# A change to a kernel

A Trainium2 kernel in Tile for eight cores. Each change is traced through the code before it is run; then its result is given, and at the end why.

## The inputs

From the reference program:

~~~python
kernel_name = 'mk_prb_d2_jaxref_r8_865e07'
~~~

The reference program's inputs, by name, type and shape, before any split over the cores:

~~~text
L0_attn_x: bfloat16 [4, 1024, 128]
L0_attn_Wq: bfloat16 [128, 128]
L0_attn_Wk: bfloat16 [128, 128]
L0_attn_Wv: bfloat16 [128, 128]
L0_attn_Wo: bfloat16 [128, 128]
L0_attn_q_scale: bfloat16 [16]
L0_attn_k_scale: bfloat16 [16]
L0_ffn_router_w: bfloat16 [128, 8]
L0_ffn_router_b: bfloat16 [8]
L0_ffn_w1: bfloat16 [8, 128, 512]
L0_ffn_b1: bfloat16 [8, 512]
L0_ffn_w2: bfloat16 [8, 512, 128]
L0_ffn_b2: bfloat16 [8, 128]
L1_attn_ln_g: bfloat16 [128]
L1_attn_ln_b: bfloat16 [128]
L1_attn_W_in: bfloat16 [128, 640]
L1_attn_b_in: bfloat16 [640]
L1_attn_W_out: bfloat16 [256, 128]
L1_attn_b_out: bfloat16 [128]
L1_attn_gamma_q: bfloat16 [128]
L1_attn_beta_q: bfloat16 [128]
L1_attn_gamma_k: bfloat16 [128]
L1_attn_beta_k: bfloat16 [128]
L1_ffn_phi: bfloat16 [128, 64, 32]
L1_ffn_W: bfloat16 [64, 128, 128]
L1_ffn_b: bfloat16 [64, 128]
~~~

## The kernel

This version passes the check below. Parts that the changes do not touch are left out, as marked.

~~~python
from contextlib import ExitStack
import numpy as np
import ml_dtypes
import concourse.bass as bass
import concourse.tile as tile
from concourse import mybir
BF = mybir.dt.bfloat16
F32 = mybir.dt.float32
I32 = mybir.dt.int32
U32 = mybir.dt.uint32
OP = mybir.AluOpType
AF = mybir.ActivationFunctionType
AX = mybir.AxisListType
ET = mybir.EngineType
G8 = [list(range(8))]
# ... lines 16 to 87 left out
def kernel(tc, ins, outs):
# ... lines 89 to 91 left out
    par = pid % 2
    bat = pid // 2
# ... lines 94 to 98 left out
    with ExitStack() as ctx:
        W = ctx.enter_context(tc.sbuf_pool(name="W", bufs=1))
        sm = ctx.enter_context(tc.sbuf_pool(name="sm", bufs=1))
        eps5 = W.tile([128, 1], F32, name="eps5")
# ... lines 103 to 112 left out
        ident = cA[:, 0:128]
# ... lines 114 to 146 left out
        ones1 = W.tile([128, 128], BF, name="ones1")
# ... lines 148 to 153 left out
        bout = W.tile([128, 128], BF, name="bout")
        binv = W.tile([1, 256], BF, name="binv")
        phi = W.tile([128, 2048], BF, name="phi")
# ... lines 157 to 173 left out
        kT = W.tile([128, 1024], BF, name="kT")
# ... lines 175 to 181 left out
        gT = W.tile([8, 512], BF, name="gT")
# ... lines 183 to 195 left out
        def squares(src, i):
            sq = W.tile([128, 4, 128], BF, name=f"sq{i}")
            nc.vector.tensor_tensor(sq[:], src, src, OP.mult)
            nc.vector.tensor_reduce(ssq[:, 64 * i : 64 * i + 64], sq[:].rearrange("p a (h e) -> p (a h) e", e=8), AX.X, OP.add)
        def scaled(eng, src, dst, i):
            eng.tensor_tensor(
                dst.rearrange("p t (h e) -> p t h e", e=8),
                src.rearrange("p t (h e) -> p t h e", e=8),
                fac[:, 64 * i : 64 * i + 64].rearrange("p (t h) -> p t h", h=16).unsqueeze(3).broadcast_to([128, 4, 16, 8]),
                OP.mult,
            )
        def values(half):
            for s in range(4):
                c0 = 16 * (s % 2)
                nc.gpsimd.tensor_copy(
# ... lines 211 to 221 stand in the diff
            else:
                (nc.vector if eng == "v" else nc.gpsimd).tensor_scalar(qTm[:, h, :], qT[:], cF[:, h : h + 1], None, OP.mult)
        def router_a():
            for t in range(4):
                nc.vector.max(m8[:, t, :], lg[:, t, :])
# ... lines 227 to 229 left out
            nc.vector.tensor_tensor(lg[:], lg[:], m8[:, :, 0:1].broadcast_to([128, 4, 8]), OP.subtract)
            nc.scalar.activation(lg[:], lg[:], AF.Exp)
        def router_b():
            for j in range(2):
                nc.vector.tensor_tensor(
                    kp[:, j, :, :],
                    cF[:, 16:24].unsqueeze(1).broadcast_to([128, 4, 8]),
                    ixf[:, :, j : j + 1].broadcast_to([128, 4, 8]),
                    OP.is_equal,
                )
            nc.vector.tensor_tensor(kp[:, 0], kp[:, 0], kp[:, 1], OP.add)
            nc.vector.tensor_tensor(lg[:], lg[:], kp[:, 0], OP.mult)
            nc.vector.tensor_reduce(gs[:], lg[:], AX.X, OP.add)
        def router_c():
            nc.vector.reciprocal(gs[:], gs[:])
            nc.vector.tensor_tensor(gate[:], lg[:], gs[:].unsqueeze(2).broadcast_to([128, 4, 8]), OP.mult)
# ... lines 246 to 254 left out
        with tc.psum_pool(name="ps0", bufs=1) as ps0:
            nc.scalar.preload_act_table_set("natural_log_exp_and_others")
            wps = ps0.tile([128, 512], BF, name="wps")
            for j in range(4):
                nc.tensor.transpose(wps[:, j * 128 : j * 128 + 128], wraw[:, j, :], ident)
# ... lines 260 to 320 left out
            for i in range(3):
                nc.tensor.transpose(mps[:, i, :], m3b[:, i, :], ident)
            qps = ps0.tile([128, 512], BF, name="wps")
            for t in range(4):
                nc.tensor.transpose(qps[:, t * 128 : t * 128 + 128], q2[:, t, :], ident)
# ... lines 326 to 328 left out
            keys(ps0, "pps", 0)
            qmask(0)
            qmask(8)
            m16 = sm.tile([16, 3], F32, name="m16")
            nc.vector.tensor_reduce(m16[:], mps[:], AX.X, OP.max)
            nc.vector.tensor_tensor(m16[:, 1:2], m16[:, 1:2], m16[:, 2:3], OP.max)
            okh = sm.tile([16, 1], BF, name="okh")
            nc.vector.tensor_scalar(okh[:], m16[:, 1:2], m16[:, 0:1], ULIM, OP.mult, OP.is_le)
            okp = ps0.tile([128, 1], F32, name="qp")
            nc.tensor.matmul(okp[:], ones1[0:16, :], okh[:], start=True, stop=True)
            qmask(4, "a")
            qmask(12, "a")
            nc.vector.tensor_copy(mask[:].rearrange("p (a f) -> p a f", a=2), cA[:, 128:256].rearrange("p (a f) -> p a f", a=2)[:, bass.ds(par, 1), :].broadcast_to([128, 2, 64]))
            nc.vector.tensor_scalar(nshift[:], okp[:], 15.5, -1e30, OP.is_lt, OP.mult)
            nc.vector.tensor_scalar(nshift[:], nshift[:], -SHIFT, None, OP.add)
# ... lines 344 to 351 left out
        for s in range(4):
            pairs.append((1, [(s, 4, 0, 256), (s, 7, 256, 64), (s, 5, 320, 192)], [(0, 64), (256, 128)]))
        pairs.append((1, [(s, 6, 128 * s, 128) for s in range(4)], "quad"))
        for s in range(4):
# ... lines 356 to 362 stand in the diff
                psA = c2.enter_context(tc.psum_pool(name="psA", bufs=1))
                hp = c2.enter_context(tc.sbuf_pool(name="hp", bufs=3))
                pp = c2.enter_context(tc.sbuf_pool(name="pp", bufs=5))
                if safe:
# ... lines 367 to 370 left out
                    nc.vector.tensor_copy(amask[:].rearrange("p (a f) -> p a f", a=1), cS[:, 0:128].rearrange("p (a f) -> p a f", a=2)[:, bass.ds(par, 1), :])
                    tmask = sp_.tile([128, 256], BF, name="tmask")
                    nc.vector.tensor_copy(tmask[:].rearrange("p (a f) -> p a f", a=1), cS[:, 128:640].rearrange("p (a f) -> p a f", a=2)[:, bass.ds(par, 1), :])
                    mrow = sp_.tile([128, 4, 16], BF, name="mrow")
                    for t in range(4):
                        for h in range(16):
                            S = psS.tile([128, 2, 512], F32, name="S")
                            nk = 256 * (t + 1)
                            for b in range((nk + 511) // 512):
                                n = min(512, nk - 512 * b)
                                last = 512 * b + n == nk
                                nc.tensor.matmul(
                                    S[:, b, 0:n], qTm[:, h, 128 * t : 128 * t + 128], kT[:, 512 * b : 512 * b + n],
                                    start=True, stop=not last, skip_group_check=True,
                                )
                                if last:
                                    nc.tensor.matmul(S[:, b, n - 256 : n], ident, tmask[:], start=False, stop=True, skip_group_check=True)
                            mx = hp.tile([128, 1], F32, name="mx")
                            nc.vector.tensor_reduce(mx[:], S[:].rearrange("p b f -> p (b f)")[:, 0:nk], AX.X, OP.max)
                            nc.vector.tensor_scalar(mrow[:, t, h : h + 1], mx[:], -1.0, None, OP.mult)
                    nm = sp_.tile([16, 512], BF, name="nm")
                    mp = psA.tile([16, 512], BF, name="h")
                    for t in range(4):
                        nc.tensor.transpose(mp[:, 128 * t : 128 * t + 128], mrow[:, t, :], ident)
                    nc.vector.tensor_copy(nm[:], mp[:])
# ... lines 396 to 401 left out
                def scores(pr, jp):
                    half, segs, diag = pr
                    end = 256 * (half + 1)
                    S = psS.tile([128, 2, 512], F32, name="S")
                    P = pp.tile([128, 2, 512], BF, name="P")
# ... lines 407 to 427 left out
                def masks(diag, P, eng=None):
                    if diag == "quad":
                        for b in range(2):
                            v = P[:, b, :].rearrange("p (s f) -> p s f", s=4)[:, :, 0:64]
                            nc.vector.tensor_tensor(v, v, mask[:, 0:64].unsqueeze(1).broadcast_to([128, 4, 64]), OP.mult)
                    else:
                        for o, n in diag:
                            v = P[:, :, o : o + n]
                            (nc.gpsimd if eng and not o else nc.vector).tensor_tensor(v, v, mask[:, 0:n].unsqueeze(1).broadcast_to([128, 2, n]), OP.mult)
                def pv(pr, Ps):
# ... lines 438 to 440 left out
                    for s, kb, off, n in segs:
                        for j in range(4):
                            st = (half, j) not in started
                            started.add((half, j))
                            nc.tensor.matmul(
                                ND[half][32 * j : 32 * j + 32, s // 2, 256 - n : 256],
                                vz[:, kb, s, 32 * j : 32 * j + 32], Ps[j % 2][:, j // 2, off : off + n],
                                start=st, stop=False, tile_position=(0, 32 * j), skip_group_check=True,
# ... lines 449 to 451 left out
                def moe_h(m):
                    e, c = m // 4, m % 4
                    hps = psA.tile([128, 512], F32, name=hname())
                    nc.tensor.matmul(hps[:], w1[:, e, c * 128 : c * 128 + 128], xno[:], start=True, stop=True)
                    hs[m] = hp.tile([128, 512], BF, name="hsb")
                    nc.vector.tensor_scalar(hs[m][:], hps[:], prm[:, m : m + 1], 0.0, OP.add, OP.max)
                def moe_y(m):
                    e, c = m // 4, m % 4
                    if c == 0:
                        ypt[0] = psA.tile([128, 4, 128], F32, name="y")
                    y = ypt[0]
                    for t in range(4):
                        nc.tensor.matmul(y[:, t, :], hs[m][:, 128 * t : 128 * t + 128], w2[:, e, c, :], start=(c == 0 and t == 0), stop=(c == 3), skip_group_check=True)
                    if c == 3:
                        ge = gate[:, :, e : e + 1].broadcast_to([128, 4, 128])
                        if e == 7:
                            for t in range(4):
                                nc.vector.scalar_tensor_tensor(xm[:, t, :], y[:, t, :], gate[:, t, 7:8], xm[:, t, :], OP.mult, OP.add)
                        else:
                            tmp = hp.tile([128, 4, 128], F32, name="ytmp")
                            nc.vector.tensor_tensor(tmp[:], y[:], ge, OP.mult)
                            if e == 0:
                                nc.gpsimd.tensor_tensor(
                                    xm[:].rearrange("r t (o d) -> r t o d", o=1),
                                    tmp[:].rearrange("r t (o d) -> r t o d", o=1),
                                    x_sb[:, :, bass.ds(par, 1), :],
                                    OP.add,
                                )
                            else:
                                nc.gpsimd.tensor_tensor(xm[:], xm[:], tmp[:], OP.add)
                mq = [0]
                def moe_unit():
                    m = mq[0]
# ... lines 485 to 493 stand in the diff
                    nd[half] = sm.tile([128, 2, 256], BF, name=f"nd{half}")
                    nc.scalar.copy(nd[half][:], ND[half][:])
                def norm_b(half):
                    if not half:
                        both = psA.tile([128, 2, 256], F32, name="h")
                        dn[half] = [both[:, 0, :], both[:, 1, :]]
                    else:
                        dn[half] = [psA.tile([128, 256], F32, name=n)[:] for n in ("y", "h")]
                    for i in (1, 0):
                        for x in range(2):
                            nc.tensor.matmul(
                                dn[half][i], cB[:, (2 * i + x) * 128 : (2 * i + x) * 128 + 128], nd[half][:, x, :],
                                start=(x == 0 and (i == 1 or half == 1)), stop=True, skip_group_check=True,
                            )
                    dc[half] = sm.tile([128, 256], F32, name=f"dc{half}")
                    nc.vector.tensor_scalar(dc[half][:], dn[half][1], DLO, DHI, OP.max, OP.min)
                    rl[half] = sm.tile([128, 256], F32, name=f"rl{half}")
                    nc.scalar.activation(rl[half][:], dc[half][:], AF.Ln, scale=LNS)
                    nc.scalar.activation(rl[half][:], rl[half][:], AF.Exp, scale=-1.0)
                def norm_c(half):
                    nc.vector.scalar_tensor_tensor(attnT[:, 256 * half : 256 * half + 256], dn[half][0], LNS, rl[half][:], OP.mult, OP.mult)
                def norm_d(half):
                    g1 = sm.tile([128, 256], BF, name=f"g1{half}")
                    nc.vector.tensor_scalar(g1[:], dc[half][:], DLO * 2, None, OP.is_gt)
                    nc.vector.scalar_tensor_tensor(g1[:], dc[half][:], DHI / 2, g1[:], OP.is_lt, OP.mult)
                    nc.vector.tensor_reduce(gsm[:, half : half + 1], g1[:], AX.X, OP.min)
                if not safe:
                    moe_unit()
                prev = None
                last = None
                for i, pr in enumerate(pairs):
                    Ps = []
                    for jp in range(2):
                        slot = 2 * i + jp
                        hn[1] = slot
                        Ps.append(scores(pr, jp))
                        if slot == 13:
                            norm_b(0)
                        elif slot == 14:
                            norm_c(0)
                        elif slot == 15:
                            pass
                        else:
# ... lines 537 to 543 stand in the diff
                                    qmask(h, e)
                            if slot == 0:
                                router_a()
                            if slot == 1:
                                router_b()
                            if slot == 2:
                                router_c()
                            if slot == 5:
                                keys(psA, hname(), 1)
                            if slot == 7:
# ... lines 554 to 564 stand in the diff
                                nc.gpsimd.tensor_copy(phio[:], phi[:, bass.ds(pid * 256, 256)])
                    if prev is not None:
                        pv(*prev)
                    prev = (pr, Ps)
                    if i == 5:
                        norm_a(0)
                    if i == 7 and not safe:
                        norm_d(0)
                while mq[0] <= 32 and not safe:
                    moe_unit()
                wo = {}
                def out_mm(half):
                    wo[half] = psA.tile([128, 2, 256], F32, name=f"ND{half}")
                    for u in range(2):
                        t = 2 * half + u
                        nc.tensor.matmul(wo[half][:, u, 0:128], gT[:, 128 * t : 128 * t + 128], b2[:], start=(u == 0), stop=False, skip_group_check=True)
                    for u in range(2):
                        t = 2 * half + u
                        nc.tensor.matmul(wo[half][:, u, 0:128], attnT[:, 128 * t : 128 * t + 128], wT[:, 384:512], start=False, stop=True, skip_group_check=True)
                mv = {}
                def out_add(half):
                    hs = slice(2 * half, 2 * half + 2)
                    nc.vector.tensor_tensor(x1[:, hs, :], xm[:, hs, :], wo[half][:, :, 0:128], OP.add)
                    st = sm.tile([128, 2, 6], F32, name=f"l1{half}_s")
                    for u in range(2):
                        nc.vector.bn_stats(st[:, u, :], x1[:, 2 * half + u, :])
                    mv[half] = st
# ... lines 592 to 611 stand in the diff
                pv(*prev)
                norm_a(1)
# ... lines 614 to 654 stand in the diff
                    return XA[t // 2][:, R, 256 + 128 * (t % 2) : 384 + 128 * (t % 2)]
                EB = TW.tile([128, 16, 512], BF, name="EB")
                fin = TW.tile([128, 4, 128], F32, name="fin")
                osb = [TW.tile([128, 2, 128], BF, name=f"osb{h}") for h in range(2)]
                psE = ct.enter_context(tc.psum_pool(name="psE", bufs=2))
                psL = ct.enter_context(tc.psum_pool(name="psL", bufs=1))
                psG = ct.enter_context(tc.psum_pool(name="psG", bufs=1))
                gcount = [0]
                def gname():
                    gcount[0] += 1
                    return f"g{gcount[0] % 2}"
                dp = ct.enter_context(tc.sbuf_pool(name="dp", bufs=4))
# ... lines 667 to 675 stand in the diff
                        for u in range(2):
                            S = psE.tile([128, 2, 512], F32, name="E")
                            for b in range(2):
                                o = 1024 * u + 512 * b
                                nc.tensor.matmul(S[:, b, :], XP[t // 2][:, 128 * (t % 2) : 128 * (t % 2) + 128], phi[:, o : o + 512], start=True, stop=True)
                            nc.vector.tensor_reduce(mm[:, u : u + 1], S[:].rearrange("p b f -> p (b f)"), AX.X, OP.max)
                        mr = dp.tile([128, 1], F32, name="mr")
                        nc.vector.tensor_tensor(mr[:], mm[:, 0:1], mm[:, 1:2], OP.max)
                        mb = dp.tile([128, 1], BF, name="mb")
# ... lines 685 to 698 stand in the diff
                    S = psE.tile([128, 4, 256], F32, name="E")
                    for b in range(4):
                        nc.tensor.matmul(S[:, b, :], xt(2 * b + p, t), phio[:], start=(b % 2 == 0), stop=True, skip_group_check=True)
                    E = dp.tile([128, 4, 256], BF, name="EA")
                    if safe:
                        SS = gp.tile([128, 4, 256], F32, name="SS")
                        nc.vector.tensor_copy(SS[:], S[:])
                        m2 = gp.tile([128, 2, 256], F32, name="m2")
                        nc.vector.tensor_tensor(m2[:], SS[:, 0:2, :], SS[:, 2:4, :], OP.max)
                        m1 = gp.tile([128, 256], F32, name="m1")
                        nc.vector.tensor_tensor(m1[:], m2[:, 0, :], m2[:, 1, :], OP.max)
                        nc.vector.tensor_tensor(SS[:], SS[:], m1[:].unsqueeze(1).broadcast_to([128, 4, 256]), OP.subtract)
                        nc.scalar.activation(E[:], SS[:], AF.Exp)
                    else:
                        nc.scalar.activation(E[:], S[:], AF.Exp)
                    Es[mt] = E
                def ea_sum(mt):
                    s1 = psG.tile([128, 256], F32, name=gname())
                    for b in range(4):
                        nc.tensor.matmul(s1[:], ident, Es[mt][:, b, :], start=(b == 0), stop=(b == 3))
                    r1 = dp.tile([128, 256], BF, name="r1")
                    l1 = dp.tile([128, 256], F32, name="l1")
                    nc.scalar.activation(l1[:], s1[:], AF.Ln)
                    nc.scalar.activation(r1[:], l1[:], AF.Exp, scale=-1.0)
                    Dms[mt] = dp.tile([128, 4, 256], BF, name="Dm")
                    nc.vector.tensor_tensor(Dms[mt][:], Es[mt][:], r1[:].unsqueeze(1).broadcast_to([128, 4, 256]), OP.mult)
                sl = [psL.tile([128, 2, 256], F32, name=f"sl{i}") for i in range(2)]
                def ea_slots(mt):
                    p, t = (mt // 2) % 2, 2 * (mt // 4) + mt % 2
                    for b in range(4):
                        nc.tensor.matmul(
                            sl[b // 2][:, b % 2, :], xk(2 * b + p, t), Dms[mt][:, b, :],
                            start=(mt == 0 and b % 2 == 0), stop=(mt == 7), skip_group_check=True,
                        )
                xo = gp.tile([128, 4, 128], BF, name="xo")
                xs = [XP[t // 2][:, 256 + 128 * (t % 2) : 384 + 128 * (t % 2)] for t in range(4)] + [xo[:, t, :] for t in range(4)]
                st2 = gp.tile([128, 8, 6], F32, name="st2")
                rs2 = gp.tile([128, 8], F32, name="rs2")
                wg = gp.tile([128, 640], BF, name="wg")
                lnb = gp.tile([128, 1], BF, name="lnb")
                bcol = gp.tile([128, 3], F32, name="bcol")
                bv = gp.tile([1, 256], BF, name="bv")
                gqs = gp.tile([128, 2], F32, name="gqs")
                xn2 = gp.tile([128, 8, 128], BF, name="xn2")
                xT2 = gp.tile([128, 1024], BF, name="xT2")
                kTg = gp.tile([128, 1024], BF, name="kTg")
# ... lines 745 to 758 stand in the diff
                    for t in range(4 * g, 4 * g + 4):
                        nc.vector.bn_stats(st2[:, t, :], xs[t])
                    mvs[g] = ln_finish(nc, gp, st2[:, 4 * g : 4 * g + 4, :], 4, f"l2{g}", 0.0)
                def g_rs(g):
                    r = rs2[:, 4 * g : 4 * g + 4]
                    nc.scalar.activation(r, mvs[g][1][:], AF.Ln, bias=eps5[:])
                    nc.scalar.activation(r, r, AF.Exp, scale=-0.5)
                def g_norm(g):
                    for t in range(4 * g, 4 * g + 4):
                        u = t - 4 * g
                        nc.vector.tensor_scalar(xn2[:, t, :], xs[t], mvs[g][0][:, u : u + 1], rs2[:, t : t + 1], OP.subtract, OP.mult)
                def g_trans(g):
                    xT2p = psG.tile([128, 512], BF, name=gname())
# ... lines 772 to 781 stand in the diff
                nc.vector.tensor_scalar(gqs[:], prm[:, 39:41], 1.0 / 1024, None, OP.mult)
                for k in range(8):
                    ea_logits(k)
                    if k > 0:
                        ea_sum(k - 1)
                    if k > 2:
# ... lines 788 to 794 stand in the diff
                        nc.vector.tensor_tensor(bcol[:, 0:2], bps[:, 0:2], prm[:, 32:34], OP.add)
                        nc.vector.tensor_tensor(bcol[:, 2:3], bps[:, 2:3], prm[:, 36:37], OP.add)
                    if k == 2:
                        bvp = psG.tile([1, 256], F32, name=gname())
                        nc.tensor.matmul(bvp[:], lnb[:], win[:, 256:512], start=True, stop=True)
                        nc.vector.tensor_tensor(bv[:], bvp[:], binv[:], OP.add)
                    if k == 3:
                        g_stats(1)
                    if k == 4:
# ... lines 804 to 810 stand in the diff
                nc.scalar.preload_act_table_set("silu_and_others")
                def z_mm(h):
                    zp = psG.tile([128, 512], F32, name=gname())
                    nc.tensor.matmul(zp[:], wg[:, 512:640], xT2[:, h * 512 : h * 512 + 512], start=True, stop=True)
                    z = gp.tile([128, 512], BF, name=f"z{h}")
                    nc.scalar.activation(z[:], zp[:], AF.Silu, bias=bcol[:, 2:3])
                    return z
                def v_mm(g):
                    vp = psE.tile([128, 4, 256], F32, name="E")
                    for u in range(4):
                        k = 4 * g + u
                        nc.tensor.matmul(vp[:, u, :], ones1[0:1, :], bv[:], start=(u % 2 == 0), stop=False, skip_group_check=True)
                        nc.tensor.matmul(vp[:, u, :], xT2[:, k * 128 : k * 128 + 128], wg[:, 256:512], start=False, stop=True, skip_group_check=True)
                    nc.scalar.activation(vg[:, 4 * g : 4 * g + 4, :], vp[:], AF.Silu)
                def u_mm():
# ... lines 826 to 831 stand in the diff
                ea_slots(6)
                ea_slots(7)
                slT = TW.tile([128, 4, 256], BF, name="slT")
                nc.vector.tensor_copy(slT[:, 0:2, :], sl[0][:])
                nc.scalar.copy(slT[:, 2:4, :], sl[1][:])
                v_mm(0)
                yp = [psL.tile([128, 4, 128], F32, name=f"sl{i}") for i in range(2)]
                for i in range(2):
                    for n in range(8):
                        for b in range(2):
                            g = n % 4
                            nc.tensor.matmul(
                                yp[i][32 * g : 32 * g + 32, 2 * b + n // 4, :], slT[:, 2 * i + b, n * 32 : n * 32 + 32], fw[:, n, :],
                                start=(n < 4 and b == 0), stop=False, tile_position=(0, 32 * g), skip_group_check=True,
                            )
                for i in range(2):
                    for b in range(2):
                        for h in range(2):
                            nc.tensor.matmul(yp[i][:, 2 * b + h, :], cB[0:8, 512 + 128 * h : 640 + 128 * h], fbr[:], start=False, stop=True, skip_group_check=True)
# ... lines 851 to 860 stand in the diff
                nc.vector.tensor_copy(yv[:, 2:4, 1, :, 0:128], yv[:, 2:4, 0, :, 0:128])
                with tc.collective(replica_groups=G8, shared_outs=[yall[:]], sems=1) as cc:
                    (ry,) = cc.sems
                    i3 = cc.remote_dma_broadcast_einops(
# ... lines 865 to 886 stand in the diff
                            t = 2 * half + u
                            nc.tensor.matmul(
                                cps[half][:, u, 0:129], EB[:, c, t * 128 : t * 128 + 128],
# ... lines 890 to 907 stand in the diff
                    for h in range(2):
                        cq = slice(256 * q, 256 * q + 256)
                        nc.vector.tensor_tensor(gg[:, h, cq], op[h][:, cq], uT[:, h, cq], OP.mult)
                gws = {}
                def gw_mm(q):
                    gws[q] = psE.tile([128, 2, 128], F32, name="E")
                    for u in range(2):
# ... lines 915 to 922 stand in the diff
                comb(1, range(8, 16))
                rrec = gp.tile([128, 4], F32, name="rrec")
                every = [TW.tile([128, 2, 8, 128], BF, name=n) for n in ("XA0", "every1")]
                for half in range(2):
                    hs = slice(2 * half, 2 * half + 2)
                    nc.vector.tensor_tensor(fin[:, hs, :], x1[:, hs, :], gws[half][:], OP.add)
                    nc.vector.reciprocal(rrec[:, hs], cps[half][:, :, 128:129].rearrange("p u o -> p (u o)"))
                    for t in (2 * half, 2 * half + 1):
                        nc.vector.scalar_tensor_tensor(osb[half][:, t % 2, :], cps[half][:, t % 2, 0:128], rrec[:, t : t + 1], fin[:, t, :], OP.mult, OP.add)
                with tc.collective(replica_groups=G8, shared_outs=[every[0][:], every[1][:]], sems=2) as cc:
                    incs = [
                        cc.remote_dma_broadcast_einops(every[h][:], osb[h][:], remote_sem=cc.sems[h], repeat="R p t d -> S p t R d")
                        for h in range(2)
                    ]
                    for h in range(2):
                        cc.wait_inc(cc.sems[h], incs[h], acquire=[every[h][:]])
# ... lines 939 to 945 left out
                return gi
        attention(False)
        order.__exit__(None, None, None)
        gi = tail(False)
        cnt = nc.values_load(gi[0:1, 0:1], min_val=0, max_val=128)
# ... lines 951 to 955 left out
~~~

## The check

Each version is built for the chip and then run in the instruction-level simulator with its race detector on. The run must end, and the outputs must be finite and agree with the reference within bounds. A version can fail by a data race, a semaphore race, a deadlock, NaN or inf, wrong values, a read of memory that it has not written, or a refusal by the build. The simulator fills memory that was never written with NaN and refuses most reads of bytes that still belong to an earlier tile. Tile gives a tile its slot at its first write; tiles of one tag take their slots in the order in which the code first writes them, while other ready work may be reordered; a deadlock over slots is found when the kernel is built.

## Change 1, to the kernel above

~~~diff
--- before.py
+++ after.py
@@ -211,11 +211,14 @@
                     vz[:, 4 * half : 4 * half + 4, s, :].rearrange("p k (j c) -> p k j c", c=32)[:, :, :, c0 : c0 + 8],
                     kv[:, 4 * half : 4 * half + 4, 128:256].rearrange("p k (j c) -> p k j c", c=32)[:, :, :, 8 * s : 8 * s + 8],
                 )
-        def keys(pool, tag, half):
+        def keys(pool, tag, half, eng=None):
             kps = pool.tile([128, 512], BF, name=tag)
             for c in range(4):
                 nc.tensor.transpose(kps[:, c * 128 : c * 128 + 128], k2[:, 4 * half + c, :], ident)
-            nc.scalar.copy(kT[:, 512 * half : 512 * half + 512], kps[:])
+            if half:
+                nc.vector.tensor_copy(kT[:, 512:1024], kps[:])
+            else:
+                nc.scalar.copy(kT[:, 0:512], kps[:])
         def qmask(h, eng="v"):
             if eng == "a":
                 nc.scalar.activation(qTm[:, h, :], qT[:], AF.Copy, scale=cF[:, h : h + 1])
@@ -356,7 +359,20 @@
             pairs.append((1, [(s, 2, 0, 256), (s, 3, 256, 256)], []))
         gsm = W.tile([128, 8], F32, name="gsm")
         x1 = W.tile([128, 4, 128], F32, name="x1")
-        XP = [W.tile([128, 516], BF, name=f"XP{h}") for h in range(2)]
+        XP = [W.tile([128, 512], BF, name=f"XP{h}") for h in range(2)]
+        xps1 = {}
+        late = {}
+        def normalise(half, mu1, rs1, pool, name):
+            xps1[half] = pool.tile([128, 256], BF, name=name)
+            for u in range(2):
+                t = 2 * half + u
+                nc.vector.tensor_scalar(XP[half][:, 256 + 128 * u : 384 + 128 * u], x1[:, t, :], mu1[:, u : u + 1], rs1[:, u : u + 1], OP.subtract, OP.mult)
+                nc.tensor.transpose(xps1[half][:, u * 128 : u * 128 + 128], XP[half][:, 256 + 128 * u : 384 + 128 * u], ident)
+        def transposed(half, safe):
+            if safe:
+                nc.vector.tensor_copy(XP[half][:, 0:256], xps1[half][:])
+            else:
+                nc.vector.tensor_scalar(XP[half][:, 0:256], xps1[half][:], gsm[:, 2:3], None, OP.mult)
         def attention(safe):
             with ExitStack() as c2:
                 psS = c2.enter_context(tc.psum_pool(name="psS", bufs=2))
@@ -485,9 +501,11 @@
                     if safe or m > 32:
                         return
                     mq[0] += 1
+                    if m % 4 == 0 and m > 0:
+                        moe_y(m - 1)
                     if m < 32:
                         moe_h(m)
-                    if m > 0:
+                    if m % 4:
                         moe_y(m - 1)
                 nd, dn, rl, dc, g1 = {}, {}, {}, {}, {}
                 def norm_a(half):
@@ -537,7 +555,7 @@
                             moe_unit()
                         if not safe:
                             if last is not None:
-                                masks(*last, eng=slot > 5)
+                                masks(*last, eng=5 < slot < 10)
                             last = (pr[2], Ps[-1])
                             if i < 3:
                                 for h, e in {0: ((5, "a"), (13, "a")), 2: ((6, "a"),), 3: ((14, "a"),), 4: ((11, "v"),), 5: ((7, "v"), (15, "v"))}.get(slot, ()):
@@ -554,11 +572,11 @@
                                 bp2 = psA.tile([128, 64], BF, name=hname())
                                 nc.tensor.transpose(bp2[:], prow[:], ident[0:64, 0:64])
                                 nc.vector.tensor_copy(prm[:, 32:64], bp2[:, 32:64])
-                            if slot == 15:
+                            if slot == 17:
                                 gps = psA.tile([8, 512], BF, name=hname())
                                 for t in range(4):
                                     nc.tensor.transpose(gps[:, t * 128 : t * 128 + 128], gb[:, t, :], ident)
-                                nc.scalar.copy(gT[:], gps[:])
+                                nc.vector.tensor_copy(gT[:], gps[:])
                             if slot == 12:
                                 sqp = hp.tile([128, 2048], BF, name="sqp")
                                 nc.gpsimd.tensor_tensor(sqp[:], phi[:], phi[:], OP.mult)
@@ -592,20 +610,17 @@
                 def out_ln(half):
                     mu1, var1 = ln_finish(nc, sm, mv[half], 2, f"l1{half}", 0.0)
                     rs1 = sm.tile([128, 2], F32, name=f"rs1{half}")
+                    mv[half] = (mu1, rs1)
+                    if half:
+                        late["ln"] = (mu1, var1, rs1)
+                        late["norm_d"] = norm_d
+                        return
                     nc.scalar.activation(rs1[:], var1[:], AF.Ln, bias=eps5[:])
                     nc.scalar.activation(rs1[:], rs1[:], AF.Exp, scale=-0.5)
-                    mv[half] = (mu1, rs1)
-                def out_norm(half):
-                    mu1, rs1 = mv[half]
-                    xp1 = psA.tile([128, 256], BF, name="ND0")
-                    for u in range(2):
-                        t = 2 * half + u
-                        nc.vector.tensor_scalar(XP[half][:, 256 + 128 * u : 384 + 128 * u], x1[:, t, :], mu1[:, u : u + 1], rs1[:, u : u + 1], OP.subtract, OP.mult)
-                        nc.tensor.transpose(xp1[:, u * 128 : u * 128 + 128], XP[half][:, 256 + 128 * u : 384 + 128 * u], ident)
-                    if safe:
-                        nc.vector.tensor_copy(XP[half][:, 0:256], xp1[:])
-                    else:
-                        nc.vector.tensor_scalar(XP[half][:, 0:256], xp1[:], gsm[:, 2:3], None, OP.mult)
+                def out_norm_a(half):
+                    normalise(half, *mv[half], psA, "h" if half else "ND0")
+                def out_norm_b(half):
+                    transposed(half, safe)
                 out_mm(0)
                 if not safe:
                     masks(*last)
@@ -614,41 +629,29 @@
                 out_add(0)
                 norm_b(1)
                 if not safe:
-                    pbp = psA.tile([128, 16], F32, name="y")
+                    pbp = psA.tile([128, 16], F32, name="h")
                     for c in range(16):
                         nc.tensor.matmul(pbp[:, c : c + 1], sqp[:, 128 * c : 128 * c + 128], ones1[:, 0:1], start=(c == 0), stop=True, skip_group_check=True)
                 out_ln(0)
-                for half in range(2):
-                    nc.vector.memset(XP[half][:, 512:516], 1.0)
-                norm_c(1)
-                out_mm(1)
                 if not safe:
                     pg = sm.tile([128, 16], F32, name="pg")
                     nc.vector.tensor_scalar(pg[:], pbp[:], 12.0, None, OP.is_le)
                     pgm = sm.tile([128, 1], BF, name="pgm")
                     nc.vector.tensor_reduce(pgm[:], pg[:], AX.X, OP.min)
-                    pgc = psA.tile([128, 1], F32, name="y")
+                    pgc = psA.tile([128, 1], F32, name="h")
                     nc.tensor.matmul(pgc[:], ones1[:], pgm[:], start=True, stop=True)
-                out_add(1)
+                norm_c(1)
                 if not safe:
                     nc.vector.tensor_scalar(gsm[:, 2:3], pgc[:], 127.5, None, OP.is_gt)
-                out_norm(0)
+                out_mm(1)
+                out_norm_a(0)
+                out_add(1)
+                out_norm_b(0)
                 out_ln(1)
-                if not safe:
-                    norm_d(1)
-                    nc.vector.tensor_reduce(XP[1][:, 512:513], gsm[:, 0:3], AX.X, OP.min)
-                out_norm(1)
         def tail(safe):
             with ExitStack() as ct:
                 TW = ct.enter_context(tc.sbuf_pool(name="TW", bufs=1))
-                XA = [TW.tile([128, 8, 516], BF, name=f"XA{h}") for h in range(2)]
-                with tc.collective(replica_groups=G8, shared_outs=[XA[0][:], XA[1][:]], sems=2) as cc:
-                    incs = [
-                        cc.remote_dma_broadcast_einops(XA[h][:], XP[h][:], remote_sem=cc.sems[h], repeat="R p f -> S p R f")
-                        for h in range(2)
-                    ]
-                    for h in range(2):
-                        cc.wait_inc(cc.sems[h], incs[h], acquire=[XA[h][:]])
+                XA = [TW.tile([128, 8, 512], BF, name=f"XA{h}") for h in range(2)]
                 def xt(R, t):
                     return XA[t // 2][:, R, 128 * (t % 2) : 128 * (t % 2) + 128]
                 def xk(R, t):
@@ -667,9 +670,9 @@
                 gp = ct.enter_context(tc.sbuf_pool(name="gp", bufs=1))
                 order = tc.manual_schedule(engines={ET.PE, ET.Activation, ET.DVE})
                 order.__enter__()
-                if safe:
+                nm = TW.tile([1, 512], BF, name="nmB") if safe else None
+                def row_max():
                     nc.gpsimd.tensor_copy(phio[:], phi[:, bass.ds(pid * 256, 256)])
-                    nm = TW.tile([1, 512], BF, name="nmB")
                     nmp = psG.tile([1, 512], BF, name=gname())
                     for t in range(4):
                         mm = dp.tile([128, 2], F32, name="mm")
@@ -685,14 +688,14 @@
                         nc.vector.tensor_scalar(mb[:], mr[:], -1.0, None, OP.mult)
                         nc.tensor.transpose(nmp[:, 128 * t : 128 * t + 128], mb[:], ident)
                     nc.vector.tensor_copy(nm[:], nmp[:])
-                def eb(c):
-                    S = psE.tile([128, 2, 512], F32, name="E")
-                    for b in range(2):
-                        for h in range(2):
-                            nc.tensor.matmul(S[:, b, 256 * h : 256 * h + 256], phi[:, (2 * c + b) * 128 : (2 * c + b) * 128 + 128], XP[h][:, 0:256], start=(h == 0), stop=not safe, skip_group_check=True)
+                def eb(h, c):
+                    S = psE.tile([128, 4, 256], F32, name="E")
+                    for b in range(4):
+                        o = (4 * c + b) * 128
+                        nc.tensor.matmul(S[:, b, :], phi[:, o : o + 128], XP[h][:, 0:256], start=(b % 2 == 0), stop=not safe, skip_group_check=True)
                         if safe:
-                            nc.tensor.matmul(S[:, b, :], ones1[0:1, :], nm[:], start=False, stop=True, skip_group_check=True)
-                    nc.scalar.activation(EB[:, 2 * c : 2 * c + 2, :], S[:], AF.Exp)
+                            nc.tensor.matmul(S[:, b, :], ones1[0:1, :], nm[:, 256 * h : 256 * h + 256], start=False, stop=True, skip_group_check=True)
+                    nc.scalar.activation(EB[:, 4 * c : 4 * c + 4, 256 * h : 256 * h + 256], S[:], AF.Exp)
                 Es, Ss, Dms = {}, {}, {}
                 def ea_logits(mt):
                     p, t = (mt // 2) % 2, 2 * (mt // 4) + mt % 2
@@ -745,14 +748,9 @@
                 qTg = gp.tile([128, 512], BF, name="qTg")
                 vg = gp.tile([128, 8, 256], BF, name="vg")
                 uT = gp.tile([128, 2, 512], BF, name="uT")
-                for h in range(2):
-                    xw = XP[h][:, 256:512].rearrange("p (t d) -> p t d", t=2)
-                    xq = x1[:, 2 * h : 2 * h + 2, :]
-                    nc.gpsimd.tensor_tensor(xq, xq, xw, OP.add)
-                oth = bat * 2 + (1 - par)
-                for h in range(2):
-                    nc.gpsimd.tensor_copy(xo[:, 2 * h : 2 * h + 2, :].rearrange("p (o t) d -> p o (t d)", o=1), XA[h][:, bass.ds(oth, 1), 256:512])
-                nc.gpsimd.tensor_tensor(x1[:], x1[:], bout[:].unsqueeze(1).broadcast_to([128, 4, 128]), OP.add)
+                ysb = TW.tile([128, 4, 2, 260], BF, name="ysb")
+                yall = TW.tile([128, 8, 260], BF, name="yall")
+                yv = ysb[:].rearrange("p b u (h e) -> p b u h e", h=2)
                 gi = None
                 mvs = {}
                 def g_stats(g):
@@ -772,10 +770,36 @@
                     for t in range(4):
                         nc.tensor.transpose(xT2p[:, t * 128 : t * 128 + 128], xn2[:, 4 * g + t, :], ident)
                     nc.vector.tensor_copy(xT2[:, 512 * g : 512 * g + 512], xT2p[:])
-                eb(0)
+                mu1, var1, rs1 = late["ln"]
+                if not safe:
+                    eb(0, 0)
+                nc.scalar.activation(rs1[:], var1[:], AF.Ln, bias=eps5[:])
+                nc.scalar.activation(rs1[:], rs1[:], AF.Exp, scale=-0.5)
+                normalise(1, mu1, rs1, psG, gname())
+                transposed(1, safe)
+                with tc.collective(replica_groups=G8, shared_outs=[XA[0][:], XA[1][:]], sems=2) as cc:
+                    incs = [
+                        cc.remote_dma_broadcast_einops(XA[h][:], XP[h][:], remote_sem=cc.sems[h], repeat="R p f -> S p R f")
+                        for h in range(2)
+                    ]
+                    for h in range(2):
+                        cc.wait_inc(cc.sems[h], incs[h], acquire=[XA[h][:]])
+                for h in range(2):
+                    xw = XP[h][:, 256:512].rearrange("p (t d) -> p t d", t=2)
+                    xq = x1[:, 2 * h : 2 * h + 2, :]
+                    nc.gpsimd.tensor_tensor(xq, xq, xw, OP.add)
+                oth = bat * 2 + (1 - par)
+                for h in range(2):
+                    nc.gpsimd.tensor_copy(xo[:, 2 * h : 2 * h + 2, :].rearrange("p (o t) d -> p o (t d)", o=1), XA[h][:, bass.ds(oth, 1), 256:512])
+                nc.gpsimd.tensor_tensor(x1[:], x1[:], bout[:].unsqueeze(1).broadcast_to([128, 4, 128]), OP.add)
+                nc.gpsimd.memset(yv[:, :, :, :, 128:130], 1.0)
+                if safe:
+                    row_max()
+                    eb(0, 0)
                 g_stats(0)
+                eb(0, 1)
                 g_rs(0)
-                eb(1)
+                eb(0, 2)
                 g_norm(0)
                 nc.vector.tensor_scalar(wg[:], win[:], prm[:, 37:38], None, OP.mult)
                 nc.vector.tensor_copy(lnb[:], prm[:, 38:39])
@@ -788,7 +812,15 @@
                         ea_slots(k - 3)
                     if k == 0:
                         g_trans(0)
+                    if k == 6 and not safe:
+                        fl = sm.tile([128, 1], BF, name="fl")
+                        nc.vector.tensor_reduce(fl[:], gsm[:, 0:3], AX.X, OP.min)
+                        nc.vector.tensor_copy(
+                            ysb[:].rearrange("p b u (h e) -> p (b u h) e", h=2)[:, :, 129:130], fl[:].unsqueeze(1).broadcast_to([128, 16, 1])
+                        )
                     if k == 1:
+                        if not safe:
+                            late["norm_d"](1)
                         bps = psG.tile([128, 4], F32, name=gname())
                         for j, o in enumerate((0, 128, 512)):
                             nc.tensor.matmul(bps[:, j : j + 1], win[:, o : o + 128], lnb[:], start=(j == 0), stop=True, skip_group_check=True)
@@ -804,7 +836,7 @@
                         g_rs(1)
                     if k == 5:
                         g_norm(1)
-                    if k == 6:
+                    if k == 7:
                         g_trans(1)
                 ea_sum(7)
                 ea_slots(5)
@@ -826,6 +858,7 @@
                     up = psE.tile([128, 2, 512], F32, name="E")
                     for h in range(2):
                         nc.tensor.matmul(up[:, h, :], wg[:, h * 128 : h * 128 + 128], xT2[:, 0:512], start=True, stop=True)
+                    for h in range(2):
                         nc.scalar.activation(uT[:, h, :], up[:, h, :], AF.Silu, bias=bcol[:, h : h + 1])
                 z0 = z_mm(0)
                 z1 = z_mm(1)
@@ -851,10 +884,6 @@
                 nc.vector.tensor_scalar(kTg[:, 0:512], z0[:], prm[:, 41:42], prm[:, 42:43], OP.mult, OP.add)
                 nc.vector.tensor_scalar(qTg[:], z0[:], gqs[:, 0:1], gqs[:, 1:2], OP.mult, OP.add)
                 nc.vector.tensor_scalar(kTg[:, 512:1024], z1[:], prm[:, 41:42], prm[:, 42:43], OP.mult, OP.add)
-                ysb = TW.tile([128, 4, 2, 260], BF, name="ysb")
-                yall = TW.tile([128, 8, 260], BF, name="yall")
-                yv = ysb[:].rearrange("p b u (h e) -> p b u h e", h=2)
-                nc.gpsimd.memset(yv[:, :, :, :, 128:130], 1.0)
                 nc.vector.tensor_copy(yv[:, 0:2, 0, :, 0:128], yp[0][:].rearrange("p (b h) e -> p b h e", b=2))
                 nc.scalar.copy(yv[:, 2:4, 0, :, 0:128], yp[1][:].rearrange("p (b h) e -> p b h e", b=2))
                 nc.vector.tensor_copy(yv[:, 0:2, 1, :, 0:128], yv[:, 0:2, 0, :, 0:128])
@@ -865,22 +894,21 @@
                         yall[:], ysb[:].rearrange("p b u f -> p (b u) f"), remote_sem=ry, rearrange="R p S f -> S p R f"
                     )
                     cc.wait_inc(ry, i3, acquire=[yall[:]])
+                sps = {}
+                def sp_mm(k, name):
+                    sps[k] = psG.tile([128, 512], F32, name=name)
+                    nc.tensor.matmul(sps[k][:], kTg[:, k * 128 : k * 128 + 128], qTg[:], start=True, stop=True)
+                sp_mm(0, "g0")
+                sp_mm(1, "g1")
                 v_mm(1)
                 u_mm()
                 nc.scalar.preload_act_table_set("natural_log_exp_and_others")
-                if not safe:
-                    gm = sm.tile([128, 1], BF, name="gm")
-                    nc.vector.tensor_reduce(gm[:], XA[1][:, :, 512:513].rearrange("p r o -> p (r o)"), AX.X, OP.min)
-                    gc = psG.tile([1, 1], F32, name=gname())
-                    nc.tensor.matmul(gc[:], gm[:], ones1[:, 0:1], start=True, stop=True)
-                    gi = W.tile([1, 1], I32, name="gi")
-                    nc.vector.tensor_copy(gi[:], gc[:])
                 A = TW.tile([128, 8, 512], BF, name="XA1")
                 op = [psL.tile([128, 512], F32, name=f"sl{h}") for h in range(2)]
                 def op_mm(k):
                     for h in range(2):
                         nc.tensor.matmul(op[h][:], vg[:, k, h * 128 : h * 128 + 128], A[:, k, :], start=(k == 0), stop=(k == 7))
-                cps = [psG.tile([128, 2, 256], F32, name="g1"), None]
+                cps = [None, None]
                 def comb(half, cs):
                     for c in cs:
                         for u in range(2):
@@ -890,18 +918,23 @@
                                 yall[:, c // 2, (c % 2) * 130 : (c % 2) * 130 + 129],
                                 start=(c == 0 and u == 0), stop=(c == 15), skip_group_check=True,
                             )
+                def square(k):
+                    rl = gp.tile([128, 512], BF, name=f"rl{k % 2}")
+                    nc.vector.tensor_scalar(rl[:], sps[k][:], 0.0, None, OP.max)
+                    nc.vector.tensor_tensor(A[:, k, :], rl[:], rl[:], OP.mult)
+                ebs = [(0, 3), (1, 0), (1, 1), (1, 2), (1, 3)]
                 for k in range(8):
-                    sp = psG.tile([128, 512], F32, name="g0")
-                    nc.tensor.matmul(sp[:], kTg[:, k * 128 : k * 128 + 128], qTg[:], start=True, stop=True)
-                    rl = gp.tile([128, 512], BF, name=f"rl{k % 2}")
-                    nc.vector.tensor_scalar(rl[:], sp[:], 0.0, None, OP.max)
-                    nc.vector.tensor_tensor(A[:, k, :], rl[:], rl[:], OP.mult)
-                    if k < 6:
-                        eb(2 + k)
+                    square(k)
+                    if k == 1:
+                        cps[0] = psG.tile([128, 2, 256], F32, name="g1")
+                    if 0 < k < 7:
+                        sp_mm(k + 1, "g0")
+                    if k < 5:
+                        eb(*ebs[k])
                     if k > 0:
                         op_mm(k - 1)
-                    if k > 1:
-                        comb(0, (2 * k - 4, 2 * k - 3))
+                    if 1 < k < 6:
+                        comb(0, range(4 * k - 8, 4 * k - 4))
                 op_mm(7)
                 gg = gp.tile([128, 2, 512], BF, name="gg")
                 for q in range(2):
@@ -915,8 +948,14 @@
                         t = 2 * q + u
                         for h in range(2):
                             nc.tensor.matmul(gws[q][:, u, :], gg[:, h, t * 128 : t * 128 + 128], wout[:, h, :], start=(h == 0 and u == 0), stop=(h == 1), skip_group_check=True)
-                comb(0, range(12, 16))
                 gw_mm(0)
+                if not safe:
+                    gm = sm.tile([128, 1], BF, name="gm")
+                    nc.vector.tensor_reduce(gm[:], yall[:, :, 129:130].rearrange("p r o -> p (r o)"), AX.X, OP.min)
+                    gc = psG.tile([1, 1], F32, name="g0")
+                    nc.tensor.matmul(gc[:], gm[:], ones1[:, 0:1], start=True, stop=True)
+                    gi = W.tile([1, 1], I32, name="gi")
+                    nc.vector.tensor_copy(gi[:], gc[:])
                 cps[1] = psG.tile([128, 2, 256], F32, name="g0")
                 comb(1, range(0, 8))
                 gw_mm(1)
~~~

### Trace

1. Hunks in order.
   - `keys`: half 1 evacuates on VectorE; the new `eng` parameter is unused.
   - `XP` shrinks from 516 to 512 columns. `normalise` and `transposed` are hoisted, with dicts `xps1` and `late`.
   - `moe_unit` puts `moe_y(m - 1)` ahead of `moe_h(m)` when m is a multiple of 4.
   - `masks` uses GpSimd for slots 6 to 9 only. `gps` moves from slot 15 to slot 17, with a VectorE copy.
   - `out_ln(1)` defers its activations. `pbp` and `pgc` change tag from "y" to "h", and the end of attention is reordered.
   - Tail: `XA` has 512 columns and its collective moves behind `eb(0, 0)` and the half-1 normalisation. `eb` works per half. `ysb`, `yall` and the memset come earlier.
   - The flag `fl` travels in column 129 of `ysb`. `norm_d(1)` runs at k == 1, and `g_trans(1)` at k == 7.
   - `sp_mm` is split from `square`, `comb` is regrouped, and `gm`, `gc` and `gi` move to the end.

2. `keys`: VectorE reads bf16 PSUM and writes `kT[:, 512:1024]` in SBUF. That is legal, and the columns match the old `512 * half` slice.

3. `moe_unit`: does any y get lost or read a missing `hs`?
   - m=0 issues h(0). m=1 to 3 issue h(m), y(m-1). m=4 issues y(3), h(4). m=32 issues y(31) alone.
   - All of y(0) to y(31) appear once, each after its h, and `hp` with 3 buffers holds at most two live `hsb`.

4. `gps` at slot 17: `gT` is first read by `out_mm(0)`, after the loop, so it is still written first. The tag comes from `hname()`, whose body is left out. The tile lives only from four transposes to one copy, so any tag it gets is released by that copy.

5. End of attention: could "h" cycle between TensorE and VectorE?
   - First writes of "h": `dn[1][1]`, `pbp`, `pgc`. `dn[1][1]` is read only by the `dc` tensor_scalar; `norm_d` reads `dc`, not PSUM. `pbp` waits on `dc`, and `pgc` on `pg`.
   - VectorE order: out_add(0), dc, ln_finish(0), pg, pgm, norm_c(1), gsm[2], two normalises, out_add(1), transposed(0), ln_finish(1).
   - TensorE order: dn, pbp, pgc, out_mm(1), two transposes. pgc needs pgm, out_mm(1) needs norm_c(1), and gsm[2] needs pgc.
   - Each dependency points backwards in both lists. `norm_c(1)` also needs `rl` from ScalarE, which needs only `dc`.
   - "ND0" passes from `wo[0]` to `xps1[0]` after `out_add(0)`. No cycle remains.

6. Deferred work: do `mu1`, `var1`, `rs1` and `dc[1]` outlive `c2`?
   - `ln_finish(nc, sm, ...)` and `rs1 = sm.tile` use `sm`, opened on the outer stack, and `dc` is `sm.tile` as well.
   - `rs1` is written by Ln and Exp in tail before `normalise(1, ...)` reads it. `norm_d(1)` at k == 1 touches only `sm` tiles and `gsm`. Those closures are sound.
   - `xps1[1]` lives in `psG`, read by `transposed(1, safe)` while that pool is open.

7. XA: does anything read it before the collective, or read columns that no longer exist?
   - `eb(0, 0)` reads only `XP[0][:, 0:256]`, written by `out_norm_b(0)`.
   - The `xo` copy and `ea_logits` are written after the `wait_inc(... acquire=[XA[h][:]])` calls. The only reader of column 512, the old `gm`, is removed; the `XP` memset goes with it.
   - `x1` is updated by GpSimd after `normalise(1)` has read it, an ordering that Tile tracks.

8. `eb(h, c)`: `S` is [128, 4, 256] fp32, two banks.
   - b=0 and b=2 start; b=1 and b=3 find their bits cleared by that start and overwrite, which the Trainium skill's PSUM page states for a matmul without `first_mm`.
   - In the safe case the `nm` matmul follows each b and accumulates into the same columns. `nm` is created outside `row_max` and written by its copy before `eb(0, 0)`, so the closure finds it.
   - Coverage of half 0: c=0, 1, 2 early, c=3 at k=0. Half 1: c=0 to 3 at k=1 to 4. All 16 blocks of both halves are filled.

9. `psG` tags, non-safe: normalise takes g1, g_trans(0) g0, ea_sum(0) g1, bps g0, ea_sum(1) g1, bvp g0, ea_sum(2) g1, ea_sum(3) g0, ea_sum(4) g1, ea_sum(5) g0, ea_sum(6) g1, g_trans(1) g0, ea_sum(7) g1, z0 g0, z1 g1.
   - Each has its reader issued without needing a later TensorE tile of the same tag.
   - Then sp_mm(0) takes g0 and sp_mm(1) g1. Safe mode shifts parity by one through `nmp`; the waits still point backwards.

10. Main loop.
   - k=0: square(0), eb(0,3).
   - k=1: square(1) frees g1; `cps[0]` is named but unwritten; sp_mm(2) takes g0 after square(0).
   - k=2: square(2), sp_mm(3), eb(1,1), op_mm(1), comb(0, 0..3), the first write of `cps[0]`.
   - k=5: comb(0, 12..15), whose EB came at k=0.
   - k=6: sp_mm(7). k=7: square(7), op_mm(6), then op_mm(7).
   - Afterwards `gc` takes g0 after square(7), and `cps[1]` takes g0 after the `gi` copy. Is `gc` stuck behind VectorE? `gm` follows `gg` on VectorE and `gw_mm(0)` needs `gg`, so the chain closes forwards.
   - `A` reuses the tag XA1: its first write waits for the readers of `XA[1]`, all issued before `square(0)`.

11. The flag: which bytes carry it?
   - `ysb` is 4·2·260; split as h=2, e=130, column 129 occurs 16 times at stride 130, matching `broadcast_to([128, 16, 1])`.
   - The memset writes 128:130, and VectorE overwrites 129 at k == 6. Later copies touch 0:128 only, so 129 survives into the collective.
   - `fl` reads gsm 0 (`norm_d(0)`), 1 (k == 1) and 2, all written.
   - On arrival `yall[:, R, 129]` holds core R's flag per partition; the minimum over R, then the sum over 128 partitions, gives 128 as before. `comb` reads offsets 0:129 and 130:259, so column 129 never enters the product.

12. `u_mm` issues both matmuls, then both Silu activations, in separate banks of `up`. PSUM pools in tail: psE 4, psL 2, psG 2 banks, eight in all. SBUF shrinks in XP and XA and gains only `fl`.

13. Weighing: no fault follows from the printed lines. The riskiest new access is the tail use of attention's deferred state with the late XA collective, closed by the `sm` allocations and by `wait_inc(... acquire=[XA[h][:]])` ahead of every XA reader. The next riskiest is the reuse of "h" by `pbp`, closed by the `dc` read that precedes it. The left-out `hname` body and lines 951 to 955 stay unseen. The forecast is that the version passes.

Verdict before the run: it passes the check (chance of passing: 82 in 100).

### Result

The version passed the check.

## Why change 1 passed

A near version deadlocked:

~~~text
concourse.bass_interp.DeadlockException: Deadlock detected!
Tile g0_1778 (needed by I-1779, InstMatmult from kernel.py::910) is waiting for a slot of tag 'g0' (without tag= or offset=, a tile's tag is its name) of pool 'psG' (bufs=1); all of that tag's slots are held by g0_1756.
If the tiles on a line above must be live at the same time, raise bufs= for their tag or give some of them another tag.
Core 0, ins I-1781, InstTensorCopy from kernel.py::912 deadlocked waiting for instruction I-1779, InstMatmult from kernel.py::910 to complete in instruction I-1781
[cut]
~~~

From that version to this one:

~~~diff
--- before.py
+++ after.py
@@ -904,11 +904,4 @@
                 u_mm()
                 nc.scalar.preload_act_table_set("natural_log_exp_and_others")
-                if not safe:
-                    gm = sm.tile([128, 1], BF, name="gm")
-                    nc.vector.tensor_reduce(gm[:], yall[:, :, 129:130].rearrange("p r o -> p (r o)"), AX.X, OP.min)
-                    gc = psG.tile([1, 1], F32, name=gname())
-                    nc.tensor.matmul(gc[:], gm[:], ones1[:, 0:1], start=True, stop=True)
-                    gi = W.tile([1, 1], I32, name="gi")
-                    nc.vector.tensor_copy(gi[:], gc[:])
                 A = TW.tile([128, 8, 512], BF, name="XA1")
                 op = [psL.tile([128, 512], F32, name=f"sl{h}") for h in range(2)]
@@ -957,4 +950,11 @@
                             nc.tensor.matmul(gws[q][:, u, :], gg[:, h, t * 128 : t * 128 + 128], wout[:, h, :], start=(h == 0 and u == 0), stop=(h == 1), skip_group_check=True)
                 gw_mm(0)
+                if not safe:
+                    gm = sm.tile([128, 1], BF, name="gm")
+                    nc.vector.tensor_reduce(gm[:], yall[:, :, 129:130].rearrange("p r o -> p (r o)"), AX.X, OP.min)
+                    gc = psG.tile([1, 1], F32, name="g0")
+                    nc.tensor.matmul(gc[:], gm[:], ones1[:, 0:1], start=True, stop=True)
+                    gi = W.tile([1, 1], I32, name="gi")
+                    nc.vector.tensor_copy(gi[:], gc[:])
                 cps[1] = psG.tile([128, 2, 256], F32, name="g0")
                 comb(1, range(0, 8))
~~~

The easiest place to break is the reuse of tag "g0" in `psG` (bufs=1) once `sp_mm(0, "g0")` and `sp_mm(1, "g1")` run before the loop. `sps[0]` keeps g0 until `square(0)` reads it on VectorE. PE, Activation and DVE are under `tc.manual_schedule`, so their written order stands.

In the near version `gc = psG.tile([1, 1], F32, name=gname())` stood before the loop. By the printed calls it is the sixteenth `gname()` of the non-safe pass, hence g0, as the message says: g0_1778 waits for g0_1756, which is `sps[0]`, the g0 tile that the code writes last before `gc`. `nc.vector.tensor_copy(gi[:], gc[:])`, I-1781, waits for the matmul I-1779 and stands before `square(0)`, the only reader that can free the slot.

The passing version takes `gc` as "g0" after `gw_mm(0)`. By then `square(7)` has read the last g0 tile, written by `sp_mm(7)` at k=6; the `gi` copy then frees g0 for `cps[1]`. In the kernel before the change the score tiles came after `gc`, so no tile waited on a later VectorE read. The rule follows from the message and the fixed order: a one-slot tag cannot be retaken while its last reader queues behind the taker's own reader.

On a chip. No chip run of this version is shown, and a pass in the simulator leaves that open.

The trace in hindsight. The forecast was right. Step 10 decided it: it asks whether `gc` is "stuck behind VectorE" and places it after `square(7)`, the order whose loss deadlocked the near version. Step 9's tag list recounts correctly: fifteen `gname()` calls, `z0` on g0 and `z1` on g1. Step 13 ranks other accesses as the riskiest and leaves out g0, which the near run shows to be the fragile one. Step 4 rests on `hname`, and step 6 partly on the body of `ln_finish`, both left out. The pass settles the slot doubts of steps 5, 9 and 10 for the build. Whether the safe path executed is not shown.

To carry over. When a change opens tiles of a one-slot tag early, place every later tile of that tag after the reader that frees the slot in each manually ordered engine's list, and work out alternating names such as `gname()` by count.
